# A change to a kernel

A Trainium2 kernel in raw Bass. Each change is traced through the code before it is run; then its result is given, and at the end why.

## The inputs

From the reference program:

~~~python
kernel_name = 'mk_macaron_d2_jaxref_r8_3e36d1'
~~~

The reference program's inputs, by name, type and shape:

~~~text
L0_attn_x: float32 [8, 256, 128]
L0_attn_Wqkv: float32 [384, 128]
L0_attn_Wout: float32 [128, 128]
L0_attn_bout: float32 [128]
L0_ffn_gate_w: float32 [128, 8]
L0_ffn_w1: float32 [8, 128, 512]
L0_ffn_w2: float32 [8, 512, 128]
L1_attn_W_q: float32 [128, 128]
L1_attn_b_q: float32 [128]
L1_attn_W_k: float32 [128, 128]
L1_attn_b_k: float32 [128]
L1_attn_W_v: float32 [128, 128]
L1_attn_b_v: float32 [128]
L1_attn_W_o: float32 [128, 128]
L1_attn_b_o: float32 [128]
L1_attn_rel_k_table: float32 [5, 8]
L1_attn_rel_v_table: float32 [5, 8]
L1_ffn_gate_W: float32 [8, 128]
L1_ffn_w1_e: float32 [8, 128, 512]
L1_ffn_w3_e: float32 [8, 128, 512]
L1_ffn_w2_e: float32 [8, 512, 128]
L1_ffn_w1_s: float32 [8, 128, 64]
L1_ffn_w3_s: float32 [8, 128, 64]
L1_ffn_w2_s: float32 [8, 64, 128]
~~~

## The kernel

This version passes the check below. Parts that the changes do not touch are left out, as marked.

~~~python
from contextlib import ExitStack
import numpy as np
import concourse.bass as bass
from concourse import mybir
FP32 = mybir.dt.float32
BF16 = mybir.dt.bfloat16
FP32R = mybir.dt.float32r
I32 = mybir.dt.int32
U32 = mybir.dt.uint32
ALU = mybir.AluOpType
ACT = mybir.ActivationFunctionType
AX = mybir.AxisListType
P = 128
B, S, D = 8, 256, 128
TPB = S // P
T = B * TPB
# ... lines 17 to 21 left out
GROUP = 4
# ... lines 23 to 31 left out
CAP = 2 * S // E
# ... lines 33 to 36 left out
class Net:
    def __init__(self, nc, ctx):
# ... lines 39 to 47 left out
        self.ident = self.sb("ident", [P, P])
# ... lines 49 to 51 left out
        self.bank = [self.scores[:, n // 2, n % 2, :] for n in range(4)] + [b[:, :] for b in later]
# ... lines 53 to 60 left out
        self.best = self.sb("best8", [B * E, 8])
# ... lines 62 to 65 left out
        self.xload = [self.sem(f"x_loaded_{g}") for g in range(T // GROUP)]
# ... lines 67 to 71 left out
        views, at = {}, 0
# ... lines 73 to 92 left out
        self.sem, self.base = net.shared(name)
        net.counts[name] = self.base + 16 * many
    def at(self, n):
        return self.base + 16 * n
class Chain:
    def __init__(self, eng, sem, base=0):
        self.eng, self.sem, self.base, self.n = eng, sem, base, 0
# ... lines 100 to 105 left out
class Tally:
    def __init__(self, net, name, per, turns=B):
        self.sem, self.base = net.shared(name)
        self.new = self.base == 0
        self.per = per
        net.counts[name] = self.base + turns * per
# ... lines 112 to 114 left out
    def at(self, n, k):
        return n * self.per + (self.base + k + 1)
class Spread:
    def __init__(self, net, name):
        self.net = net
# ... lines 120 to 123 left out
    def vector(self, dve, g):
        net, v = self.net, self.net.nc.vector
        tiles = range(g * GROUP, (g + 1) * GROUP)
        if self.first:
            dve.wait_ge(net.xload[g], 16)
        for t in tiles:
            ins = v.bn_stats(net.stats[:, t, :], net.x[:, t, :])
        ins.then_inc(self.own, 1)
        dve.wait_ge(self.own, 2 * g + 1)
        for t in tiles:
            ins = v.bn_aggr(net.mv[:, t, :], net.stats[:, t, :])
        ins.then_inc(self.own, 1)
        dve.wait_ge(self.own, 2 * g + 2)
        at = slice(g * GROUP, (g + 1) * GROUP)
        v.tensor_scalar_add(net.vareps[:, at], net.mv[:, at, 1], EPS).then_inc(self.var_ready, 1)
    def gpsimd(self, pool):
        net = self.net
        for g in range(T // GROUP):
            pool.wait_ge(self.var_ready, g + 1)
            at = slice(g * GROUP, (g + 1) * GROUP)
# ... lines 144 to 147 left out
class Front:
    def __init__(self, net, name, gate_w, loaded, normed, split=False):
        self.net, self.gate_w, self.loaded, self.normed, self.split = net, gate_w, loaded, normed, split
        groups = T // GROUP
        self.spread = Spread(net, name)
# ... lines 153 to 158 left out
        if split:
            self.lower = Tally(net, "front_lower", T // GROUP, 1)
    def vector(self, dve, chain, between=lambda g: None):
        net, v = self.net, self.net.nc.vector
        def lower(g):
            at = slice(g * GROUP * P, (g + 1) * GROUP * P)
            dve.wait_ge(self.xnT.sem, self.xnT.at(0, g + 1))
            v.tensor_tensor(net.xnT_lower[:, at], net.xnT[:, at], net.xnT_upper[:, at],
                            ALU.subtract).then_inc(self.lower.sem, 1)
        self.spread.vector(dve, 0)
        for g in range(T // GROUP):
            if (g + 1) * GROUP < T:
                self.spread.vector(dve, g + 1)
            self.spread.wait(dve, g)
            for t in range(g * GROUP, (g + 1) * GROUP):
                ins = normalise(net, self.normed[:, t, :], t)
            ins.then_inc(self.xn.sem, 1)
            between(g)
            if self.split and g:
                lower(g - 1)
        if self.split:
            lower(T // GROUP - 1)
        dve.wait_ge(self.logits.sem, self.logits.at(0, 1))
        lg = net.bank[7][:, 0:T * E].rearrange("p (t e) -> p t e", e=E)
        chain.then_wait(v.reduce_max(net.rmax[:, :], lg, AX.X))
        v.tensor_tensor(net.logit[:, :, :], lg, net.rmax[:, :].unsqueeze(2).to_broadcast([P, T, E]),
                        ALU.subtract).then_inc(self.logit.sem, 1)
        dve.wait_ge(self.exps.sem, self.exps.at(0, 1))
        chain.then_wait(v.reduce_sum(net.rsum[:, :], net.prob[:, :, :], AX.X))
        chain.then_wait(v.reciprocal(net.rsum[:, :], net.rsum[:, :]))
        chain.then_wait(v.tensor_tensor(net.prob[:, :, :], net.prob[:, :, :],
                                        net.rsum[:, :].unsqueeze(2).to_broadcast([P, T, E]), ALU.mult))
    def scalar(self, act, between=lambda g: None):
        net, nc = self.net, self.net.nc
        width = GROUP * P
        for g in range(T // GROUP):
# ... lines 195 to 197 left out
            ins = nc.scalar.copy(net.xnT[:, at], net.bank[g])
            if self.split:
                ins = nc.scalar.copy(net.xnT_upper[:, at], net.bank[g])
# ... lines 201 to 203 left out
    def tensor(self, pe):
        net, nc = self.net, self.net.nc
        groups = T // GROUP
        for g in range(groups + 1):
            if g < groups:
                pe.wait_ge(self.xn.sem, self.xn.at(0, g + 1))
                for q in range(GROUP):
                    ins = nc.tensor.transpose(net.bank[g][:, q * P:(q + 1) * P],
                                              self.normed[:, g * GROUP + q, :], net.ident[:, :])
# ... lines 213 to 217 left out
            for t in range((g - 1) * GROUP, g * GROUP):
# ... lines 219 to 221 left out
def normalise(net, dst, t):
    at = slice(t, t + 1) if isinstance(t, int) else bass.ds(t, 1)
    return net.nc.vector.tensor_scalar(dst, net.x[:, at, :].rearrange("p a d -> p (a d)"), net.mv[:, at, 0],
                                       net.rstd[:, at], ALU.subtract, ALU.mult)
class ExpertChoice:
    def __init__(self, net, name, gate_w, w1, w2, loaded):
        self.net, self.w1, self.w2 = net, w1, w2
        self.before = net.ready
# ... lines 230 to 236 left out
        self.turned = Tally(net, "choice_turned", 1, once)
        self.routed = Tally(net, "choice_routed", 1, once)
        pairs = B // 2
# ... lines 240 to 245 left out
        self.spread = Tally(net, "choice_spread", E, pairs)
# ... lines 247 to 252 left out
        self.added = Tally(net, "choice_added", 2, pairs)
        net.ready = (self.added.sem, self.added.at(pairs, 0))
    def turns(self, eng, prepare, experts):
        prepare(0)
        for i in range(B // 2):
            experts(i, i + 1 < B // 2)
    def vector(self, dve):
        net, v = self.net, self.net.nc.vector
# ... lines 261 to 264 left out
        for t in (self.front.xn, self.front.logit, self.router_steps, self.picked, self.routed, self.prepared,
                  self.split_steps, self.selector,
                  self.spread, self.summed, self.added):
# ... lines 268 to 270 left out
        by_half = net.gate[:, :, :].rearrange("p t e -> p (t e)").rearrange("p (a n e) -> p n a e", a=TPB, n=B)
        chain.then_wait(v.tensor_copy(by_half, net.prob[:, :, :].rearrange("p (n a) e -> p n a e", a=TPB)))
        dve.wait_ge(self.probT_psum.sem, self.probT_psum.at(0, 1))
        chain.then_wait(v.tensor_copy(net.probT[:, :], net.bank[7][0:B * E, 256:512]))
# ... lines 275 to 281 left out
        chain.then_wait(v.tensor_tensor_scan(net.probT[:, :], net.leftT[:, :], net.leftT[:, :], 0.0,
                                             ALU.add, ALU.max))
        chain.then_wait(v.tensor_tensor(net.posT[:, :], net.probT[:, :], net.leftT[:, :], ALU.mult))
        v.tensor_copy(net.posTb[:, :], net.posT[:, :]).then_inc(self.picked.sem, 1)
        dve.wait_ge(self.turned.sem, self.turned.at(0, 1))
        for k, dst in enumerate((net.gate, net.pos)):
            src = net.bank[7][:, k * T * E:(k + 1) * T * E].rearrange("p (a n e) -> p n a e", a=TPB, n=B)
# ... lines 289 to 292 left out
        def prepare_tile(i, q):
            t = i * 4 + q
            at = slice(t, t + 1) if isinstance(t, int) else bass.ds(t, 1)
# ... lines 296 to 298 left out
            normalise(net, net.xnq[:, q, :], t).then_inc(self.split_steps.sem, 1)
# ... lines 300 to 307 left out
        def select(i):
            dve.wait_ge(self.bcast.sem, self.bcast.at(i, 0))
            at = slice(i, i + 1) if isinstance(i, int) else bass.ds(i, 1)
# ... lines 311 to 317 left out
        def spread(i, e):
            dve.wait_ge(self.bcast.sem, self.bcast.at(i, e + 1))
            dve.wait_ge(self.combined.sem, self.combined.at(i, max(e - 3, 0)))
            v.tensor_scalar(net.back[:, e % 4, :], net.bank[6 + e % 2][:, 0:S], net.number_col[:, :], None,
                            ALU.is_equal).then_inc(self.spread.sem, 1)
        def add(i, e):
            dve.wait_ge(self.combined.sem, self.combined.at(i, e + 1))
            if e:
                dve.wait_ge(self.summed.sem, self.summed.at(i, e))
            for q in range(4):
                t = i * 4 + q
                at = slice(t, t + 1) if isinstance(t, int) else bass.ds(t, 1)
                z = net.bank[4 + q // 2][:, (q % 2) * D:(q % 2 + 1) * D]
                if e == 0:
                    ins = v.tensor_scalar(net.acc[:, q, :], z, net.gate[:, at, e], None, ALU.mult)
                else:
                    ins = v.scalar_tensor_tensor(net.acc[:, q, :], z, net.gate[:, at, e], net.acc[:, q, :],
                                                 ALU.mult, ALU.add)
            ins.then_inc(self.summed.sem, 1)
        def experts(i, more):
            for e in range(E + 2):
                if e == E and more:
                    select(i + 1)
                if e < E:
                    spread(i, e)
                if e >= 2:
                    add(i, e - 2)
# ... lines 345 to 347 left out
            v.tensor_copy(net.accb[:, :, :], net.acc[:, :, :]).then_inc(self.added.sem, 1)
            dve.wait_ge(self.added.sem, self.added.at(i, 1))
            at = slice(i * 4, i * 4 + 4) if isinstance(i, int) else bass.ds(i * 4, 4)
            v.scalar_tensor_tensor(net.x[:, at, :], net.accb[:, :, :], 0.5, net.x[:, at, :], ALU.mult,
                                   ALU.add).then_inc(self.added.sem, 1)
        self.turns(dve, prepare, experts)
    def gpsimd(self, pool):
        self.front.spread.gpsimd(pool)
    def scalar(self, act):
        net, nc = self.net, self.net.nc
# ... lines 358 to 360 left out
        def gathered(i):
            for b in range(2):
                act.wait_ge(self.gathered.sem, self.gathered.at(i, b + 1))
                nc.scalar.copy(net.xgT[:, :, b, :], net.bank[6 + b].rearrange("p (e k) -> p e k", e=E)
# ... lines 365 to 370 left out
        def results(i, e):
            act.wait_ge(self.down.sem, self.down.at(i, e + 1))
            act.wait_ge(self.combined.sem, self.combined.at(i, max(e - 1, 0)))
            nc.scalar.copy(net.y[:, e % 2, :], net.bank[2 + e % 2][:, 0:D]).then_inc(self.ycopied.sem, 1)
# ... lines 375 to 383 left out
    def tensor(self, pe):
        net, nc, mm = self.net, self.net.nc, self.net.nc.tensor.matmul
        if not self.before:
            pe.wait_ge(net.const, 4)
        for t in (self.front.xnT_psum, self.front.logits, self.probT_psum, self.turned, self.gathered, self.bcast,
# ... lines 389 to 393 left out
        for tt in range(TPB):
            ins = nc.tensor.transpose(net.bank[7][0:B * E, 256 + tt * P:256 + (tt + 1) * P],
                                      pr[:, tt * B * E:(tt + 1) * B * E], net.ident[:, :])
        ins.then_inc(self.probT_psum.sem, 1)
        pe.wait_ge(self.picked.sem, self.picked.at(0, 1))
        for k, src in enumerate((net.gateT, net.posT)):
            for tt in range(TPB):
                ins = nc.tensor.transpose(net.bank[7][:, (k * TPB + tt) * B * E:(k * TPB + tt + 1) * B * E],
                                          src[:, tt * P:(tt + 1) * P], net.ident[0:B * E, 0:B * E])
        ins.then_inc(self.turned.sem, 1)
        pe.wait_ge(self.routed.sem, self.routed.at(0, 1))
        pe.wait_ge(*self.loaded)
        def gather(i):
            pe.wait_ge(self.spread.sem, self.spread.at(i, 0))
# ... lines 408 to 415 left out
        def broadcast(i, e):
# ... lines 417 to 419 left out
            pe.wait_ge(self.spread.sem, self.spread.at(i, max(e - 1, 0)))
            mm(net.bank[6 + e % 2][:, 0:S], net.rowsel[:, e * P:(e + 1) * P], net.posTb[:, :], start=True,
# ... lines 422 to 435 left out
        def combine(i, e):
            pe.wait_ge(self.ycopied.sem, self.ycopied.at(i, e + 1))
            pe.wait_ge(self.spread.sem, self.spread.at(i, e + 1))
            pe.wait_ge(self.summed.sem, self.summed.at(i, e))
            for tt in range(TPB):
                for b in range(2):
                    rows = slice(CAP * b, CAP * (b + 1))
                    ins = mm(net.bank[4 + b][:, tt * D:(tt + 1) * D], net.back[rows, e % 4, tt * P:(tt + 1) * P],
# ... lines 444 to 457 left out
def choice_buffers(net):
    rows, pairs = B * E, B // 2
    v = net.carve(net.late[:, net.choice_at:], dict(row_selectors=(rows, pairs * E * P, BF16), row_selector=(rows, E * P, BF16),
                              pick_number_T_bf16=(rows, S, BF16), pick_number_T=(rows, S, FP32), prob_T=(rows, S, FP32),
                              left_T=(rows, S, FP32), gate_T=(rows, S, FP32), pick_number=(P, T * E, FP32),
                              pick_results=(P, 2 * D, FP32)))
    net.shared_upper = net.late_rounded[:, net.choice_at + CHOICE_WORDS - 2 * F:]
    net.rowsels = v["row_selectors"].rearrange("r (i m) -> r i m", i=pairs)
    net.rowsel, net.posTb, net.posT = v["row_selector"], v["pick_number_T_bf16"], v["pick_number_T"]
    net.probT, net.leftT, net.gateT = v["prob_T"], v["left_T"], v["gate_T"]
    net.pos = v["pick_number"].rearrange("p (t e) -> p t e", e=E)
    net.y = v["pick_results"].rearrange("p (a d) -> p a d", a=2)
    net.xnq = net.prod2[:, :, :, :].rearrange("p a b d -> p (a b) d")
    net.pick = net.xnT_upper.rearrange("p (q e k) -> p q e k", q=4, e=E)
    parts = net.xnT_lower[:, 0:2 * 4 * D].rearrange("p (i q d) -> p i q d", i=2, q=4)
    net.xnq_upper, net.xnq_lower = parts[:, 0], parts[:, 1]
    third = net.choice_at // 3
    net.back = net.late[:, third:2 * third].rearrange("p (a k) -> p a k", a=4)
    net.xgT = net.late[:, 2 * third:3 * third].rearrange("p (e b k) -> p e b k", e=E, b=2)
    net.numbers = net.sb("numbers_row", [P, CAP])
    net.number_col = net.sb("numbers_column", [P, 1])
    net.choice_steps = net.sem("choice_constants_steps")
    net.choice_const = net.sem("choice_constants_ready")
def choice_constants(net, pool):
# ... lines 482 to 487 left out
    g.tensor_scalar(net.number_col[CAP:P, :], net.number_col[CAP:P, :], float(-CAP), None,
                    ALU.add).then_inc(net.choice_steps, 1)
    pool.wait_ge(net.choice_steps, 3)
    view = net.rowsels[:, :, :].rearrange("r i (e b k) -> r (i e) b k", e=E, b=2)
    for i in range(B // 2):
        part = view[:, i * E:(i + 1) * E, :, :]
        ins = g.affine_select(out=part, in_=part, compare_op=ALU.is_equal, fill=0.0, base=-2 * E * i,
                              pattern=[[-1, E], [-E, 2], [0, CAP]], channel_multiplier=1)
    ins.then_inc(net.choice_const, 1)
def token_buffers(net):
    v = net.carve(net.late[:, 0:net.choice_at + CHOICE_WORDS - 2 * F],
                  dict(block_rows=(P, BLOCKS * ROW, FP32), block_T=(P, 2 * 2 * P, FP32)))
    at = BLOCKS * ROW
    net.rows = v["block_rows"][:, 0:T * TOP * ROW].rearrange("p (t k w) -> p t k w", t=T, k=TOP)
    net.back_rows = v["block_rows"][:, 0:T * TOP * D].rearrange("p (t k d) -> p t k d", t=T, k=TOP)
    net.block_rows = v["block_rows"].rearrange("p (b w) -> p b w", b=BLOCKS)
    net.block_T = net.late_rounded[:, at:at + 4 * P].rearrange("p (i s k) -> p i s k", i=2, s=2)
    net.results = net.xnT[:, 0:SLOTS * D].rearrange("p (s d) -> p s d", s=SLOTS)
    net.hidden = net.hid[:, 0].rearrange("p (s f) k -> p s (f k)", s=2)
    net.hiddenT = net.hid[:, 1].rearrange("p (s f) k -> p s f k", s=2)
    net.place = net.sb("row_places", [P, T, TOP], U32)
    net.chosen = net.sb("chosen_bf16", [P, T, E], BF16)
    net.blocks = net.sb("blocks_by_expert", [P, E])
    net.block_end = net.sb("block_ends", [P, E])
    net.expert_of = net.sb("expert_of_block", [1, BLOCKS], I32)
    net.before_it = net.sb("tokens_before", [P, P], BF16)
    net.every = net.sb("tokens_all", [P, P], BF16)
    net.resume = net.sb("scan_resume", [P, E, T])
    net.block_sizes = net.sb("block_sizes", [P, T])
    net.block_numbers = net.sb("block_numbers", [1, BLOCKS])
    net.empty_row = net.sb("empty_row", [P, ROW])
    net.token_steps = net.sem("token_constants_steps")
    net.token_const = net.sem("token_constants_ready")
# ... lines 521 to 534 left out
class TokenChoice:
    def __init__(self, net, name, gate_w, whole, lower, upper, loaded):
        self.net, self.loaded = net, loaded
        (self.w1, self.w3, self.w2), self.lower = whole, lower
        self.uppers = upper
        self.before = net.ready
# ... lines 541 to 557 left out
        self.numbered = Tally(net, "tokens_rows_numbered", 1 + T // GROUP, 1)
# ... lines 559 to 561 left out
        self.turned = Tally(net, "tokens_turned", n, 1)
# ... lines 563 to 572 left out
        self.back = [Landed(net, f"results_back_{g}", 1) for g in range(T // GROUP)]
        self.added = Tally(net, "tokens_added", 2 * (T // GROUP), 1)
        net.ready = (self.added.sem, self.added.at(1, 0))
    def share(self, who, g):
        groups = T // GROUP
# ... lines 578 to 594 left out
    def sync(self, sp):
        net = self.net
# ... lines 597 to 604 left out
        for g, landed in enumerate(self.back):
            at = slice(g * GROUP, (g + 1) * GROUP)
            sp.dma_start(net.back_rows[:, at, :, :].rearrange("p t k d -> p t (k d)"), results[:, at, :]
                         ).then_inc(landed.sem, 16)
    def vector(self, dve):
        net, v = self.net, self.net.nc.vector
# ... lines 611 to 614 left out
        for t in (self.front.xn, self.front.lower, self.front.logit, self.router_steps, self.selected, self.placed,
                  self.experts, self.gated, self.out, self.rows_lower, self.added):
# ... lines 617 to 625 left out
        def gated(i):
            dve.wait_ge(self.act.sem, self.act.at(0, i + 1))
            dve.wait_ge(self.up.sem, self.up.at(0, 2 * i + 2))
            dve.wait_ge(self.turned.sem, self.turned.at(0, max(i - 1, 0)))
# ... lines 630 to 635 left out
        def out(i):
# ... lines 637 to 639 left out
            if kind == "shared":
                v.scalar_tensor_tensor(net.x[:, n, :], y, SHARED, net.x[:, n, :], ALU.mult,
                                       ALU.add).then_inc(self.out.sem, 1)
# ... lines 643 to 658 left out
        groups = T // GROUP
        for g in range(groups):
            at = slice(g * GROUP, (g + 1) * GROUP)
            dve.wait_ge(self.back[g].sem, self.back[g].at(1))
            v.tensor_tensor(net.back_rows[:, at, 0, :], net.back_rows[:, at, 0, :], net.back_rows[:, at, 1, :],
                            ALU.add).then_inc(self.added.sem, 1)
# ... lines 665 to 667 left out
    def add_back(self, dve, g, steps):
        net, at = self.net, slice(g * GROUP, (g + 1) * GROUP)
        dve.wait_ge(self.out.sem, self.out.at(0, T))
        dve.wait_ge(self.added.sem, self.added.at(0, steps - 1))
        net.nc.vector.tensor_tensor(net.x[:, at, :], net.x[:, at, :], net.back_rows[:, at, 0, :],
                                    ALU.add).then_inc(self.added.sem, 1)
    def token_choice(self, dve, chain):
        net, v = self.net, self.net.nc.vector
# ... lines 676 to 694 left out
        chain.then_wait(v.tensor_tensor_scan(temp[1], net.resume[:, :, :].rearrange("p e t -> p (e t)"), temp[0], 0.0,
                                             ALU.mult, ALU.add))
# ... lines 697 to 700 left out
        chain.then_wait(v.tensor_tensor_scan(net.block_end[:, :], net.blocks[:, :], net.blocks[:, :], 0.0, ALU.add,
                                             ALU.max))
        chain.then_wait(v.tensor_tensor(net.blocks[:, :], net.block_end[:, :], net.blocks[:, :], ALU.subtract))
        chain.then_wait(v.scalar_tensor_tensor(by_expert[0], net.blocks[:, :].unsqueeze(2).to_broadcast([P, E, T]),
                                               float(P), by_expert[0], ALU.mult, ALU.add))
        within = net.bank[7][:, P:2 * P].rearrange("p (t e) -> p t e", e=E)
        chain.then_wait(v.tensor_tensor(by_tile[1], within, temp[0].rearrange("p (e t) -> p t e", e=E), ALU.add))
        chain.then_wait(v.tensor_tensor(by_tile[1], by_tile[1], taken[:, :, :], ALU.mult))
        later, both = net.rmax, net.rsum
# ... lines 710 to 719 left out
        after = net.v[0:1, :, :, :].rearrange("p a b d -> p (a b d)")[:, 0:BLOCKS * E].rearrange("p (n e) -> p n e", e=E)
# ... lines 721 to 726 left out
    def gpsimd(self, pool):
        net, g = self.net, self.net.nc.gpsimd
        self.numbered.prime(pool)
        self.front.spread.gpsimd(pool)
        g.iota(net.rows[:, :, :, D:D + 1].bitcast(I32).rearrange("p t k w -> p t (k w)"), [[TOP * P, T], [1, TOP]],
               base=0, channel_multiplier=TOP).then_inc(self.numbered.sem, 1)
        for n in range(T // GROUP):
            at = slice(n * GROUP, (n + 1) * GROUP)
# ... lines 735 to 753 left out
    def scalar(self, act):
        net, nc = self.net, self.net.nc
# ... lines 756 to 761 left out
        def upper_weights(g):
            if self.splits:
                for k in self.share("scalar", g):
                    nc.scalar.copy(self.upper(k % 2, k // 2), (self.w1, self.w3)[k % 2][:, k // 2, :]
# ... lines 766 to 771 left out
        def hidden_T(i):
            act.wait_ge(self.turned.sem, self.turned.at(0, i + 1))
            act.wait_ge(self.down.sem, self.down.at(0, max(i - 1, 0)))
            nc.scalar.copy(net.hiddenT[:, i % 2, :, :].rearrange("p f k -> p (f k)"), net.bank[4]
                           ).then_inc(self.hidT.sem, 1)
        def rows_upper(b):
# ... lines 778 to 780 left out
            nc.scalar.copy(net.block_T[:, 0, b % 2, :], net.bank[7][:, 0:P]).then_inc(self.rows_upper.sem, 1)
# ... lines 782 to 790 left out
    def tensor(self, pe):
        net, nc, mm = self.net, self.net.nc, self.net.nc.tensor.matmul
        if not self.before:
            pe.wait_ge(net.const, 4)
        for t in (self.front.xnT_psum, self.front.logits, self.counted, self.up, self.turned, self.down, self.rowsT):
            t.prime(pe)
        self.front.tensor(pe)
        pe.wait_ge(self.front.lower.sem, self.front.lower.at(0, T // GROUP))
# ... lines 799 to 834 left out
        def turn_rows(b):
            pe.wait_ge(self.fetched[b // FETCH].sem, self.fetched[b // FETCH].at(1))
            pe.wait_ge(self.rows_lower.sem, self.rows_lower.at(0, b))
            nc.tensor.transpose(net.bank[7][:, 0:P], net.block_rows[:, b, 0:D],
                                net.ident[:, :]).then_inc(self.rowsT.sem, 1)
        def turn_hidden(i):
            pe.wait_ge(self.gated.sem, self.gated.at(0, i + 1))
            pe.wait_ge(self.hidT.sem, self.hidT.at(0, i))
            for f in range(FT):
                ins = nc.tensor.transpose(net.bank[4][:, f * P:(f + 1) * P],
                                          net.hidden[:, i % 2, f * P:(f + 1) * P], net.ident[:, :])
            ins.then_inc(self.turned.sem, 1)
# ... lines 847 to 877 left out
class Attention:
    def __init__(self, net, name, rel, w):
        self.net, self.name, self.rel, self.w = net, name, rel, w
        self.before = net.ready
# ... lines 882 to 885 left out
        self.spread = Spread(net, name)
# ... lines 887 to 895 left out
        self.qkT = Tally(net, "attn_qkT", 4)
# ... lines 897 to 907 left out
        self.oT = Tally(net, "attn_oT", 1)
        self.y = Tally(net, "attn_y", 1)
        self.added = Tally(net, "attn_added", 1)
# ... lines 911 to 917 left out
        net.ready = (self.added.sem, self.added.at(B, 0))
    def permute(self, copy, dst, src, back=False):
        if self.rel:
            return copy(dst[:, 0:S], src[:, 0:S])
        for tt in range(TPB):
            runs = ((slice(tt * P, tt * P + 120), slice(tt * 120, tt * 120 + 120)),
                    (slice(tt * P + 120, tt * P + 128), slice(240 + tt, 255 + tt, 2)))
            for patched, natural in runs:
                to, fro = (natural, patched) if back else (patched, natural)
                ins = copy(dst[:, to], src[:, fro])
        return ins
    def turns(self, eng, first, step):
        first()
        for n in range(B):
            step(n, n % 2, n + 1 < B, n + 2 < B)
    def vector(self, dve):
        net, v = self.net, self.net.nc.vector
        if self.before:
            dve.wait_ge(*self.before)
        for t in (self.xn, self.proj_read, self.parts, self.stacks, self.amax, self.mparts, self.special, self.attended,
                  self.added, self.vready, self.front_steps, self.max_steps, self.back_steps):
            t.prime(dve)
        self.spread.vector(dve, 0)
        if self.rel:
            v.memset(net.qs[:, :, :, :, MASKED].rearrange("p b t h s -> p (b t h) s"), 0.0)
        self.spread.wait(dve, 0)
        def normalise(n):
            dve.wait_ge(self.xnT_psum.sem, self.xnT_psum.at(n, 0))
            for tt in range(TPB):
                t = n * TPB + tt
                at = slice(t, t + 1) if isinstance(t, int) else bass.ds(t, 1)
                ins = v.tensor_scalar(net.xn[:, tt, :], net.x[:, at, :].rearrange("p a d -> p (a d)"),
                                      net.mv[:, at, 0], net.rstd[:, at], ALU.subtract, ALU.mult)
            ins.then_inc(self.xn.sem, 1)
        def project(n, b, tt, chain):
            dve.wait_ge(self.proj.sem, self.proj.at(n, tt + 1))
            main, shifted = net.bank[4], net.bank[5]
            if self.rel:
                chain(v.tensor_tensor(net.qk[:, tt, :], main[:, 0:2 * D], net.add_far[:, 0:2 * D], ALU.add))
                chain(v.tensor_tensor(net.v[:, b, tt, :], main[:, 2 * D:3 * D], net.add_far[:, 2 * D:3 * D], ALU.add))
                chain(v.tensor_tensor(net.kv2[:, b, tt, 0, :], main[:, D:3 * D], net.add_self[:, :], ALU.add))
                v.tensor_tensor(net.kv2[:, b, tt, 1, :], shifted[:, 0:2 * D], net.add_prev[:, :],
                                ALU.add).then_inc(self.proj_read.sem, 1)
# ... lines 961 to 963 left out
        def split(n, b, chain, between=lambda: None, then=lambda: None):
# ... lines 965 to 971 left out
            then()
# ... lines 973 to 985 left out
        def special_scores(n, b, chain):
# ... lines 987 to 996 left out
            chain.then_wait(v.tensor_scalar(sp[:, 0, 1, :], sp[:, 0, 1, :], net.first_row[:, :], None, ALU.add))
        def special_values(n, b, chain):
            sp = net.sp[:, b]
            dve.wait_ge(self.pspecial.sem, self.pspecial.at(n, 1))
            if self.rel:
# ... lines 1002 to 1006 left out
                chain.then_wait(v.tensor_tensor(net.prod2[:, :, 0, :], net.prod2[:, :, 0, :], net.prod2[:, :, 1, :],
                                                ALU.add))
                chain.then_wait(v.tensor_tensor(net.spsum[:, :, :], sp[:, :, 0, :], sp[:, :, 1, :], ALU.add))
# ... lines 1010 to 1016 left out
        def maximum(n, b, chain):
# ... lines 1018 to 1033 left out
            if self.rel:
                ins = v.tensor_tensor(sp, sp, net.mneg[:, :, :].unsqueeze(2).to_broadcast([P, TPB, 2, H]), ALU.add)
            else:
                ins = v.tensor_scalar(sp[:, :, 0, :], net.mneg[:, :, :], net.short_row[:, :], None, ALU.add)
            ins.then_inc(self.special.sem, 1)
        def finish(n, qt, chain):
            dve.wait_ge(self.pv_tokens.sem, self.pv_tokens.at(n, qt + 1))
            pv = net.bank[6 + qt].rearrange("p (h s) -> p h s", s=VS)
            den = net.den[:, qt, :]
            chain.then_wait(v.tensor_tensor(den, pv[:, :, HD], net.spsum[:, qt, :], ALU.add))
            chain.then_wait(v.reciprocal(den, den))
            o = net.att[:, qt, :].rearrange("p (h d) -> p h d", d=HD)
            src = pv[:, :, 0:HD]
            if self.rel:
                chain.then_wait(v.tensor_tensor(o, src, net.prod2[:, qt, 0, :].rearrange("p (h d) -> p h d", d=HD),
                                                ALU.add))
                src = o
            v.tensor_tensor(o, src, den.unsqueeze(2).to_broadcast([P, H, HD]),
                            ALU.mult).then_inc(self.attended.sem, 1)
        def add(n):
            dve.wait_ge(self.y.sem, self.y.at(n, 1))
# ... lines 1055 to 1061 stand in the diff
                ins = v.tensor_copy(net.vaug[:, :, :, 0:HD],
                                    net.v[:, b].rearrange("p t (h d) -> p t h d", d=HD))
            else:
                dve.wait_ge(self.pv.sem, self.pv.at(n, 0))
                ins = v.tensor_copy(net.vaug[:, :, :, 0:HD],
                                    net.v[:, b].rearrange("p t (h d) -> p t h d", d=HD))
            ins.then_inc(self.vready.sem, 1)
        def chain_of(tally, n):
            return Chain(dve, tally.sem, tally.at(n, 0))
# ... lines 1071 to 1089 stand in the diff
            maxima = iter(range(most))
            def some(many):
# ... lines 1092 to 1097 stand in the diff
            if with_front:
                project(n + 1, 1 - b, 1, front)
                split(n + 1, 1 - b, front, lambda: some(1), lambda: some(int(most > 4)))
                some(1)
                special_scores(n + 1, 1 - b, front)
                assert front.n == self.front_steps.per, front.n
            for a in maxima if with_max else ():
                largest(n, a)
            then()
            if with_max:
                longest = chain_of(self.max_steps, n)
                maximum(n, b, longest)
                assert longest.n == self.max_steps.per, longest.n
        def step(n, b, with_max, with_front):
            back = chain_of(self.back_steps, n)
# ... lines 1113 to 1124 stand in the diff
        self.biased.prime(pool)
        self.spread.gpsimd(pool)
        pool.wait_ge(*self.w["loaded"])
        for n in range(B):
            xt = net.x[:, n * TPB:(n + 1) * TPB, :]
            pool.wait_ge(self.xn.sem, self.xn.at(n, 1))
            g.tensor_tensor(xt, xt, self.w["bias"].unsqueeze(1).to_broadcast([P, TPB, D]),
                            ALU.add).then_inc(self.biased.sem, 1)
    def scalar(self, act):
        net, nc = self.net, self.net.nc
        for t in (self.xnT, self.qkT, self.qTb, self.exps, self.pspecial, self.pvT, self.oT):
            t.prime(act)
        def normed(n):
            act.wait_ge(self.xnT_psum.sem, self.xnT_psum.at(n, 1))
            self.permute(nc.scalar.copy, net.xnTb[:, 1:1 + S], net.bank[4][:, 0:S]).then_inc(self.xnT.sem, 1)
        def stacked(n, b, groups):
            for g in groups:
                dst = (net.qT[:, 0], net.kT[:, b, 0], net.qT[:, 1], net.kT[:, b, 1])[g]
                act.wait_ge(self.stackT.sem, self.stackT.at(n, g + 1))
                nc.scalar.copy(dst.rearrange("p j t -> p (j t)"), net.bankb[4 + g % 2]).then_inc(self.qkT.sem, 1)
        def shifted_queries(n):
            for tt in range(TPB):
                act.wait_ge(self.stackTm.sem, self.stackTm.at(n, tt + 1))
                nc.scalar.copy(net.qTm[:, tt].rearrange("p j t -> p (j t)"), net.bankb[6 + tt]
# ... lines 1149 to 1156 left out
                act.wait_ge(self.pv.sem, self.pv.at(n, max(i - 1, 0)))
                nc.scalar.activation(net.pT[:, i % 2, :, :], net.scores[:, 1], ACT.Exp).then_inc(self.exps.sem, 1)
                if i == self.units_first:
                    by_head(n, 0)
            by_head(n, 1)
        def by_head(n, qt):
            act.wait_ge(self.pv.sem, self.pv.at(n, (self.units_first, len(self.units))[qt]))
# ... lines 1164 to 1170 stand in the diff
                stacked(n, n, range(4))
# ... lines 1172 to 1183 stand in the diff
        w = self.w
        nu = len(self.units)
        pe.wait_ge(net.att_const, 1)
        pe.wait_ge(*w["loaded"])
        for t in (self.xnT_psum, self.proj, self.stackT, self.stackTm, self.a_scored, self.b_scored, self.pv,
                  self.pv_tokens, self.oT_psum, self.y):
            t.prime(pe)
# ... lines 1191 to 1204 left out
        def turn_normed(n):
            pe.wait_ge(self.xn.sem, self.xn.at(n, 1))
            pe.wait_ge(self.qkT.sem, self.qkT.at(n, 0))
            for tt in range(TPB):
                ins = nc.tensor.transpose(net.bank[4][:, tt * P:(tt + 1) * P], net.xn[:, tt, :], net.ident[:, :])
            ins.then_inc(self.xnT_psum.sem, 1)
        def project(n, tt):
            pe.wait_ge(self.xnT.sem, self.xnT.at(n, 1))
            pe.wait_ge(self.proj_read.sem, self.proj_read.at(n, tt))
# ... lines 1214 to 1219 stand in the diff
        def turn_stack(src, bank):
            for j in range(H // 2):
                ins = nc.tensor.transpose(bank[:, j * P:(j + 1) * P],
                                          src[:, 2 * j:2 * j + 2, :].rearrange("p h s -> p (h s)"), net.identb[:, :])
            return ins
        def stacks(n, b, groups):
            for g in groups:
# ... lines 1227 to 1232 stand in the diff
                turn_stack(src, net.bankb[4 + g % 2]).then_inc(self.stackT.sem, 1)
        def query_scores(n, b, a):
# ... lines 1235 to 1242 stand in the diff
            qt, kt, u = self.units[i]
            if i == 0:
                pe.wait_ge(self.qTb.sem, self.qTb.at(n, 2))
            pe.wait_ge(self.exps.sem, self.exps.at(n, i))
            score(1, net.kT[:, b, kt], net.qTm[:, qt], u, w["maskT"][kt == qt]).then_inc(self.b_scored.sem, 1)
        def shifted_queries(n, b):
            pe.wait_ge(self.mparts.sem, self.mparts.at(n, 1))
# ... lines 1250 to 1264 left out
                             stop=(kt == qt and u == 1 and jj >= 2), skip_group_check=True)
            ins.then_inc(self.pv.sem, 1)
        def by_token(n, qt):
            pe.wait_ge(self.pvT.sem, self.pvT.at(n, qt + 1))
            for c in range(H // 4):
                ins = nc.tensor.transpose(net.bank[6 + qt][:, c * P:(c + 1) * P], net.pvT[:, qt, c * P:(c + 1) * P],
                                          net.ident[:, :])
# ... lines 1272 to 1284 stand in the diff
            turn_normed(0)
            project(0, 0)
            project(0, 1)
            stacks(0, 0, range(4))
            turn_normed(1)
            for a in range(nu):
                query_scores(0, 0, a)
                if a < TPB:
                    project(1, a)
            stacks(1, 1, range(4))
            shifted_queries(0, 0)
        def step(n, b, with_max, with_front):
            if with_max:
                query_scores(n + 1, 1 - b, 0)
# ... lines 1299 to 1304 stand in the diff
                query_scores(n + 1, 1 - b, 1)
            if with_front:
                project(n + 2, 1)
            for i in range(nu):
                if i + 1 < nu:
                    key_scores(n, b, i + 1)
                values(n, b, i)
                if with_max and i + 2 < nu:
                    query_scores(n + 1, 1 - b, i + 2)
                if i == self.units_first:
                    by_token(n, 0)
            if with_front:
                stacks(n + 2, b, (0, 1))
# ... lines 1318 to 1327 stand in the diff
    net.xnTb = sb("normed_T_batch", [P, 1 + S])
    block, lower = net.sb_twice("attention_front", [P, 9 * S])
    v = net.carve(block, dict(q_k=(P, TPB * 2 * D, FP32), bf16_parts=(P, 3 * TPB * 2 * D, BF16),
                              split_rest=(P, TPB * 2 * D, FP32), special_products=(P, TPB * 2 * D, FP32)))
    net.qk = v["q_k"].rearrange("p (t c) -> p t c", t=TPB)
    net.part = v["bf16_parts"].rearrange("p (i t c) -> p i t c", i=3, t=TPB)
    net.rest = v["split_rest"].rearrange("p (t c) -> p t c", t=TPB)
    net.prod = v["special_products"].rearrange("p (t a d) -> p t a d", t=TPB, a=2)
    net.xnT_lower = lower[:, 0:T * P]
    net.vaug = sb("v_and_one", [P, TPB, H, VS])
    net.pvT = net.hid[:, 1].rearrange("p a b -> p (a b)").rearrange("p (a b) -> p a b", a=2)
    net.v = sb("v_tokens", [P, 2, TPB, D])
    net.prod2 = sb("special_values", [P, TPB, 2, D])
    net.spsum = sb("special_sum", [P, TPB, H])
    net.kv2, upper = net.sb_twice("kv_self_and_previous", [P, 2, TPB, 2, 2 * D])
    net.xnT_upper = upper[:, :, :, :, :].rearrange("p a b c d -> p (a b c d)")
    net.sp = sb("special_scores", [P, 2, TPB, 2, H])
    net.mx = sb("score_max", [P, 2, TPB, H])
    net.mneg = sb("minus_max", [P, TPB, H])
    net.mrest = sb("minus_max_rest", [P, TPB, H])
    net.qs = sb("q_stack", [P, 2, TPB, H, ST], BF16)
    net.ks = sb("k_stack", [P, TPB, H, ST], BF16)
    net.qT = net.hid[:, 0].rearrange("p a b -> p (a b)").bitcast(BF16).rearrange("p (t u k) -> p t u k", t=TPB, k=P)
    stacks = TPB * (H // 2) * P // 2
    net.late, net.late_rounded = net.sb_twice("stacks_and_choice", [P, 3 * stacks + CHOICE_WORDS])
    net.qTm = net.late[:, 0:stacks].bitcast(BF16).rearrange("p (t u k) -> p t u k", t=TPB, k=P)
    net.kT = net.late[:, stacks:3 * stacks].bitcast(BF16).rearrange("p (b t u k) -> p b t u k", b=2, t=TPB, k=P)
    net.choice_at = 3 * stacks
    net.pT = net.xnT[:, :].rearrange("p (a b k) -> p a b k", a=2, b=2)
    net.den = sb("softmax_sum", [P, TPB, H])
    net.att = sb("attended_tokens", [P, TPB, D])
    net.oT = sb("attended_T", [P, S])
    net.add_far = sb("add_far", [P, 3 * D])
    net.add_self = sb("add_self", [P, 2 * D])
    net.add_prev = sb("add_prev", [P, 2 * D])
    net.first_row = sb("first_row_mask", [P, 1])
    net.short_row = sb("short_patch_rows", [P, 1])
# ... lines 1365 to 1372 left out
def attention_constants(net, block_gpsimd):
# ... lines 1374 to 1383 left out
    for i, (base, sign) in enumerate(((S // 2 - 2, 1), (-2, 1), (S // 2 - 2, -1), (-2, -1))):
# ... lines 1385 to 1398 left out
    for kv in range(2):
        b = net.bias[:, (1 + kv) * D:(2 + kv) * D].rearrange("p (h d) -> p h d", d=HD)
        for row, dst in ((0, far[:, (1 + kv) * D:(2 + kv) * D]), (1, net.add_prev[:, kv * D:(kv + 1) * D]),
                         (2, net.add_self[:, kv * D:(kv + 1) * D])):
            ins = g.tensor_tensor(dst.rearrange("p (h d) -> p h d", d=HD), b,
                                  net.table[:, kv, row, :].unsqueeze(1).to_broadcast([P, H, HD]), ALU.add)
# ... lines 1405 to 1407 left out
def attention_mask(net, dve):
# ... lines 1409 to 1412 left out
    for tt in range(TPB):
        v.tensor_copy(net.ks[:, tt, :, MASKED], patches.unsqueeze(1).to_broadcast([P, H, 7]))
        for b in range(2):
            ins = v.tensor_scalar(net.qs[:, b, tt, :, MASKED], patches.unsqueeze(1).to_broadcast([P, H, 7]), -1.0,
                                  -NEG, ALU.add, ALU.mult)
    ins.then_inc(net.att_const, 1)
def attention_mask_members(net, pe):
    pe.wait_ge(net.made, 2)
    net.nc.tensor.transpose(net.bank[0][:, 0:7], net.member[:, :], net.ident[0:7, 0:7]).then_inc(net.patchsum, 1)
def build(nc, x, l0_qkv, l0_out, l0_bout, l1_q, l1_k, l1_v, l1_bq, l1_bk, l1_bv, l1_out, l1_bout, rel_k, rel_v,
          l0_gate, l0_w1, l0_w2, l1_gate, l1_w1, l1_w3, l1_w2, l1_s1, l1_s3, l1_s2, out, stages=range(6)):
    with ExitStack() as ctx:
# ... lines 1425 to 1465 left out
        first_attention = next((stage for stage in made if isinstance(stage, Attention)), None)
        block = ctx.enter_context(nc.Block())
        @block.sync
        def _(sp):
            for g, loaded in enumerate(net.xload):
                at = slice(g * GROUP, (g + 1) * GROUP)
# ... lines 1472 to 1497 left out
            tokens = [stage for stage in made if isinstance(stage, TokenChoice)]
# ... lines 1499 to 1506 left out
        def _(pool):
            nc.gpsimd.memset(net.ident[:, :], 1.0).then_inc(net.const, 1)
            nc.gpsimd.memset(net.minus_half[:, :], -0.5).then_inc(net.const, 1)
            pool.wait_ge(net.const, 2)
            nc.gpsimd.affine_select(out=net.ident[:, :], in_=net.ident[:, :], compare_op=ALU.is_equal, fill=0.0,
                                    base=0, pattern=[[-1, P]], channel_multiplier=1).then_inc(net.const, 1)
            pool.wait_ge(net.const, 3)
            nc.gpsimd.tensor_copy(net.identb[:, :], net.ident[:, :]).then_inc(net.const, 1)
# ... lines 1515 to 1542 left out
def kernel(**inputs):
# ... lines 1544 to 1552 left out
    out = nc.dram_tensor("out_x", (B, S, D), FP32, kind="ExternalOutput").ap()
# ... lines 1554 to 1556 left out
~~~

## The check

Each version is built for the chip and then run in the instruction-level simulator with its race detector on. The run must end, and the outputs must be finite and agree with the reference within bounds. A version can fail by a data race, a semaphore race, a deadlock, NaN or inf, wrong values, a read of memory that it has not written, or a refusal by the build. The simulator fills memory that was never written with NaN and refuses most reads of bytes that still belong to an earlier tile.

## Change 1, to the kernel above

~~~diff
--- before.py
+++ after.py
@@ -1055,7 +1055,7 @@
             dve.wait_ge(self.biased.sem, self.biased.at(n, 1))
             at = slice(n * TPB, (n + 1) * TPB) if isinstance(n, int) else bass.ds(n * TPB, TPB)
             xt = net.x[:, at, :]
-            v.tensor_tensor(xt, net.bank[1][:, 0:S].rearrange("p (a d) -> p a d", a=TPB), xt,
+            v.tensor_tensor(xt, net.bank[5][:, S:2 * S].rearrange("p (a d) -> p a d", a=TPB), xt,
                             ALU.add).then_inc(self.added.sem, 1)
         def values(n, b):
             if isinstance(n, int) and n == 0:
@@ -1071,19 +1071,19 @@
         def first():
             normalise(0)
             front = chain_of(self.front_steps, 0)
-            for g in range(1, T // GROUP):
-                self.spread.vector(dve, g)
             dve.wait_ge(net.att_const, 1)
             for tt in range(TPB):
                 project(0, 0, tt, front)
             split(0, 0, front)
+            normalise(1)
             special_scores(0, 0, front)
             assert front.n == self.front_steps.per, front.n
-            normalise(1)
+            for g in range(1, T // GROUP):
+                self.spread.vector(dve, g)
             self.spread.wait(dve, T // GROUP - 1)
             project_and_maximise(0, 0)
             values(0, 0)
-        def project_and_maximise(n, b, with_max=True, with_front=True, then=lambda: None):
+        def project_and_maximise(n, b, with_max=True, with_front=True, then=lambda: None, late=lambda: None):
             most = len(self.units)
             if with_front:
                 front = chain_of(self.front_steps, n + 1)
@@ -1092,6 +1092,7 @@
                 for _ in range(many if with_max else 0):
                     largest(n, next(maxima))
             some(1)
+            late()
             if with_front:
                 project(n + 1, 1 - b, 0, front)
             some(1)
@@ -1113,12 +1114,14 @@
             if with_front:
                 normalise(n + 2)
             special_values(n, b, back)
-            project_and_maximise(n + 1, 1 - b, with_max, with_front, lambda: finish(n, 0, back))
+            late = (lambda: None) if isinstance(n, int) and n == 0 else (lambda: add(n - 1))
+            project_and_maximise(n + 1, 1 - b, with_max, with_front, lambda: finish(n, 0, back), late)
             if with_max:
                 values(n + 1, 1 - b)
             finish(n, 1, back)
             assert back.n == self.back_steps.per, back.n
-            add(n)
+            if not with_max:
+                add(n)
         self.turns(dve, first, step)
     def gpsimd(self, pool):
         net, g = self.net, self.net.nc.gpsimd
@@ -1164,7 +1167,7 @@
             nc.scalar.copy(net.pvT[:, qt, :], net.bank[6 + qt]).then_inc(self.pvT.sem, 1)
         def turned(n):
             act.wait_ge(self.oT_psum.sem, self.oT_psum.at(n, 1))
-            self.permute(nc.scalar.copy, net.oT[:, :], net.bank[0][:, 0:S], back=True).then_inc(self.oT.sem, 1)
+            self.permute(nc.scalar.copy, net.oT[:, :], net.bank[5][:, S:2 * S], back=True).then_inc(self.oT.sem, 1)
         def first():
             for n in range(2):
                 normed(n)
@@ -1172,12 +1175,15 @@
         def step(n, b, with_max, with_front):
             special(n, b)
             shifted_queries(n)
+            if not (isinstance(n, int) and n == 0):
+                turned(n - 1)
             if with_front:
                 normed(n + 2)
             exponentials(n)
             if with_front:
                 stacked(n + 2, b, range(4))
-            turned(n)
+            if not with_max:
+                turned(n)
         self.turns(act, first, step)
     def tensor(self, pe):
         net, nc, mm = self.net, self.net.nc, self.net.nc.tensor.matmul
@@ -1214,6 +1220,8 @@
             ins = mm(net.bank[4][:, 0:3 * D], net.xnTb[:, 1 + tt * P:1 + (tt + 1) * P], w["qkv"],
                      start=True, stop=True)
             if self.rel:
+                if tt == 0 and not (isinstance(n, int) and n < 3):
+                    pe.wait_ge(self.added.sem, self.added.at(n - 3, 1))
                 ins = mm(net.bank[5][:, 0:2 * D], net.xnTb[:, tt * P:(tt + 1) * P], w["qkv"][:, D:3 * D],
                          start=True, stop=True)
             ins.then_inc(self.proj.sem, 1)
@@ -1227,6 +1235,8 @@
                 if g == 0:
                     pe.wait_ge(self.stacks.sem, self.stacks.at(n, 1))
                     pe.wait_ge(self.proj_read.sem, self.proj_read.at(n, 2))
+                if g == 1 and not (isinstance(n, int) and n < 3):
+                    pe.wait_ge(self.added.sem, self.added.at(n - 3, 1))
                 if g >= 2:
                     pe.wait_ge(self.qkT.sem, self.qkT.at(n, g - 1))
                 src = (net.qs[:, b, 0], net.ks[:, 0], net.qs[:, b, 1], net.ks[:, 1])[g]
@@ -1235,8 +1245,6 @@
             qt, kt, u = self.units[a]
             if a == 0:
                 pe.wait_ge(self.qkT.sem, self.qkT.at(n, 4))
-                if not (isinstance(n, int) and n == 0):
-                    pe.wait_ge(self.added.sem, self.added.at(n - 1, 0))
             pe.wait_ge(self.amax.sem, self.amax.at(n, a))
             score(0, net.qT[:, qt], net.kT[:, b, kt], u, w["mask"][kt == qt]).then_inc(self.a_scored.sem, 1)
         def key_scores(n, b, i):
@@ -1272,13 +1280,16 @@
             ins.then_inc(self.pv_tokens.sem, 1)
         def turn_attended(n):
             pe.wait_ge(self.attended.sem, self.attended.at(n, 2))
+            if not (isinstance(n, int) and n + 2 >= B):
+                pe.wait_ge(self.qkT.sem, self.qkT.at(n + 2, 4))
             for tt in range(TPB):
-                ins = nc.tensor.transpose(net.bank[0][:, tt * P:(tt + 1) * P], net.att[:, tt, :], net.ident[:, :])
+                ins = nc.tensor.transpose(net.bank[5][:, S + tt * P:S + (tt + 1) * P], net.att[:, tt, :],
+                                          net.ident[:, :])
             ins.then_inc(self.oT_psum.sem, 1)
         def output(n):
             pe.wait_ge(self.oT.sem, self.oT.at(n, 1))
             for tt in range(TPB):
-                y = net.bank[1][:, tt * D:(tt + 1) * D]
+                y = net.bank[5][:, S + tt * D:S + (tt + 1) * D]
                 ins = mm(y, net.oT[:, tt * P:(tt + 1) * P], w["out"], start=True, stop=True)
             ins.then_inc(self.y.sem, 1)
         def first():
@@ -1299,6 +1310,8 @@
             if with_front:
                 turn_normed(n + 2)
             key_scores(n, b, 0)
+            if not (isinstance(n, int) and n == 0):
+                output(n - 1)
             if with_front:
                 project(n + 2, 0)
             if with_max:
@@ -1318,10 +1331,11 @@
             by_token(n, 1)
             if with_front:
                 stacks(n + 2, b, (2, 3))
-            turn_attended(n)
             if with_max:
                 shifted_queries(n + 1, 1 - b)
-            output(n)
+            turn_attended(n)
+            if not with_max:
+                output(n)
         self.turns(pe, first, step)
 def attention_buffers(net):
     sb = net.sb
~~~

### Trace

1. The diff, hunk by hunk.
 - DVE `add`: its PSUM operand moves from `net.bank[1][:, 0:S]` to `net.bank[5][:, S:2 * S]`.
 - DVE `first`: `normalise(1)` moves ahead of `special_scores`; spreads of groups 1..3 move after it.
 - `project_and_maximise`: gains `late()` between the first `largest` and `project`.
 - DVE `step`: `add(n - 1)` becomes `late`; `add(n)` stays only when `not with_max`.
 - ACT `turned`: reads bank 5 upper half, is called for n-1 in step n, and for n in the last step.
 - PE `project` and `stacks`: new waits `added.at(n - 3, 1)`. `query_scores`: loses its `added` wait.
 - PE `turn_attended` and `output`: move to bank 5 columns 256..511; new wait `qkT.at(n + 2, 4)`.
 - PE `step`: `output(n - 1)` after `key_scores(n, b, 0)`; `shifted_queries(n + 1)` now precedes `turn_attended(n)`.

2. Widths. S = 2D = 256, so `S:2 * S` ends at 512 fp32, one 2 KiB bank exactly. `S + tt * P` gives 256 and 384. Each matmul writes 128 columns inside one bank. `add` has one PSUM and one SBUF input, and the Trainium skill's PSUM page allows VectorE one PSUM tensor input. `permute` receives a 256-column slice as before. The operands are legal.

3. Tally values. `at(n, k)` is `n * per + base + k + 1`. The extra 1 fits the `prime` calls, because `at(0, 1)` is used elsewhere for one completed increment. So `added.at(n - 3, 1)` means that batches 0 to n-3 are added. In step n the call is `project(n + 2, 0)`, so the wait covers batch n-1, whose output was just issued. At step 0, n+2 = 2 skips the wait and no output exists. At step 1, `project(3, 0)` waits for batch 0. At step 5, `project(7, 0)` waits for batch 4. The indices agree.

4. Who else uses bank 5? `project` writes columns 0..255 in the `rel` form, and `stacks` with g odd writes `bankb[5]`. Can `project(n+2, 0)` meet the DVE read of `add(n-1)`? The wait stands before the bank 5 matmul, so no. Without `rel` that matmul is absent, and the g == 1 wait protects `stacks`. At step 1, `stacks(3, ..)` with g = 1 waits for batch 0 in either form.

5. Can `turn_attended(n)` overwrite bank 5 while ACT copies a stack out? `qkT.at(n + 2, 4)` requires all four copies of batch n+2. The DVE reads of the projection are covered by `proj_read.at(n, 2)` in g == 0. For n = 6 and 7 there are no new stacks, and the last ones were closed in step 5.

6. In steps 6 and 7, what separates `add(n-1)` from `turn_attended(n)`, with no `stacks` wait? `late` runs `add(n-1)` before `finish(n, 1)` on DVE, and PE waits for `attended.at(n, 2)`. The skill's PSUM page calls VectorE's queue strict FIFO, and its VectorE page describes the flush between operations; `finish` also has waited chain steps between. The read is finished before `attended` counts two. This holds.

7. ACT's read in `turned(n-1)`: between the transposes and `output(n-1)`, PE in step n issues `query_scores` (banks 0 and 1), `turn_normed` (bank 4) and `key_scores` (the second score pair, banks 2 and 3). `output(n-1)` waits for `oT.at(n-1, 1)`. No PE write to bank 5 precedes that copy's completion. DVE reads bank 5 next in `add`, which waits for `y`.

8. Removed wait in `query_scores`. It kept banks 0 and 1 away from `turned` and `add`; both have left those banks. The score readers remain under `amax.at(n, a)`. Closed.

9. Deadlock, middle step n = 3. PE issues `query_scores(4, 0)`, `turn_normed(5)`, `key_scores(3, 0)`, `output(2)`, `project(5, 0)`. `output(2)` needs ACT `turned(2)`, which follows `shifted_queries(3)`; its PE half was issued in step 2. `project(5, 0)` needs `normed(5)`, after `turned(2)`, fed by the transposes already issued. Its `added` wait needs DVE past `normalise(5)`, `special_values(3)`, `largest(4, 0)` and then `y(2)`; all have sources already issued. At the end, `qkT.at(5, 4)` comes from ACT after `exponentials(3)`, which needs `values` that PE issued earlier. No cycle.

10. Last trips. Step 7 calls `project_and_maximise` with both flags false; `late()` still runs `add(6)`. Then `finish(7, 0)`, `finish(7, 1)`, `add(7)`. PE issues `output(6)`, `turn_attended(7)`, `output(7)`; ACT runs `turned(6)` and `turned(7)`. Eight of each, so `added.at(B, 0)` is met.

11. `first` on DVE. `normalise(1)` touches tiles 2 and 3, in group 0, whose spread was awaited. It waits for `xnT_psum.at(1, 0)`, so `xn` of batch 0 has been read. Could Pool's bias change x before later `bn_stats`? `spread.gpsimd` waits for `var_ready` of all four groups before the bias loop, so no. `own` still counts groups in order.

12. The reorder in PE `step`. Formerly `turn_attended(n)`, with its `attended.at(n, 2)` wait, stood before `shifted_queries(n + 1)`. ACT copies that function's result from `bankb[6 + tt]`, so PE writes banks 6 and 7. `finish(n, 1)` reads bank 7 on DVE. The printed wait is `mparts.at(n, 1)`, from `maximum(n+1)`, which comes after `finish(n, 0)` but before `values(n+1)` and `finish(n, 1)`. Is bank 7 still in use when PE writes it? By the printed wait alone, it could be. The rest of the body, from the line after `mparts`, is left out and may hold a wait on `attended`. This point cannot be settled from the printed lines.

13. Buffers `oT` and `att`. `turned(n)` rewrites `oT` only after `oT_psum(n)`, issued on PE after `output(n-1)`, and matmuls complete in program order. `finish(n+1, 0)` rewrites `att` after `pv_tokens(n+1)`, issued after `turn_attended(n)`. Both are ordered.

14. Weighing. The bank 5 move is closed by `added.at(n - 3, 1)`, `qkT.at(n + 2, 4)` and the `attended` order; the counts and the last trips close too. The remaining risk is bank 7 in `shifted_queries`, a possible PE write against the DVE read if the omitted lines do not wait for `attended`. No printed line proves that fault, and the code guards its other bank reuses with explicit waits at the point of writing. The riskiest new access is the transpose into bank 5, closed by the `qkT` wait. The forecast is a pass, with a data race as the alternative.

Verdict before the run: it passes the check (chance of passing: 62 in 100).

### Result

The version passed the check. It also gave the right result on a Trainium2 chip.

## Why change 1 passed

A near version failed with a data race:

~~~text
PsumBankConflict: PSUM bank conflict (core 0): PE WRITE(bank5) and the earlier DVE READ(bank5) both use PSUM bank 5, partitions 0-31, and nothing orders them: the earlier instruction is DVE instruction #1542 and engine PE is only synchronized with DVE instructions through #1541.
Prior Instruction I-3610 : DVE TensorTensor wait:S[attn_biased]>=10 out=[dt.float32@x_tokens_set:[[2048, 128], [1, 256]]] in=[dt.float32@bank5_set+256:[[512, 128], [1, 256]], dt.float32@x_tokens_set:[[2048, 128], [1, 256]]] op=AluOpType.add  update:S[attn_added]++1
[cut]
~~~

From that version to this one:

~~~diff
--- before.py
+++ after.py
@@ -1093,7 +1093,7 @@
                     largest(n, next(maxima))
             some(1)
+            late()
             if with_front:
                 project(n + 1, 1 - b, 0, front)
-            late()
             some(1)
             if with_front:
@@ -1221,4 +1221,6 @@
                      start=True, stop=True)
             if self.rel:
+                if tt == 0 and not (isinstance(n, int) and n < 3):
+                    pe.wait_ge(self.added.sem, self.added.at(n - 3, 1))
                 ins = mm(net.bank[5][:, 0:2 * D], net.xnTb[:, tt * P:(tt + 1) * P], w["qkv"][:, D:3 * D],
                          start=True, stop=True)
~~~

The easiest place to break is the upper half of bank 5. `add(n - 1)` now reads it on DVE, while PE's `project(n + 2, ...)` soon writes the lower half of the same bank and partitions. The Trainium skill's PSUM page says a collision goes by bank and 32-partition quadrant, so disjoint columns do not help.

Two lines hold it. `late()` stands before `project(n + 1, 1 - b, 0, front)`, so the add precedes the DVE reads that increment `proj_read`. `pe.wait_ge(self.added.sem, self.added.at(n - 3, 1))` stops PE before the `tt == 0` write to bank 5.

The near version had neither. Its message names a DVE read at `bank5_set+256`, #1542, with PE synchronized only through #1541. The PE write likely is the `tt == 1` matmul. It waits for `proj_read.at(n, tt)`, and the instruction that increments it, likely #1541, stood immediately before the late `add`. The `tt == 0` matmul was ordered, because DVE waited for `proj` before that add.

The two edits belong together. With the wait but the old place of `late()`, DVE would wait for `proj` while PE waited for `added`, a cycle by the code (not run).

The trace in hindsight. The forecast was right. Step 4 decided it: the `added` wait before the bank 5 matmul, with indices recounted in step 3 (`project(3, 0)` waits for batch 0, `project(7, 0)` for batch 4). Step 9 placed `late()` correctly and found no cycle, but did not say that its place before `project` is itself required. Step 12's doubt about bank 7 rested on left-out lines of `shifted_queries`; the simulator reported no such conflict in this version, though the guarding line is not printed. Step 14's claim that the code "guards its other bank reuses with explicit waits" was a generalisation, not a check of that reuse.

To carry over. When a PSUM result moves into another bank's free columns, check every other engine's access to that bank and quadrant, and check that the new wait and the reader's place on its queue together give order without a cycle.
